# A change to a kernel

A Trainium2 kernel in raw Bass. Each change is traced through the code before it is run; then its result is given, and at the end why.

## The kernel

This version passes the check below. Parts that the changes do not touch are left out, as marked.

~~~python
from contextlib import ExitStack
import concourse.bass as bass
from concourse import mybir
F32 = mybir.dt.float32
BF16 = mybir.dt.bfloat16
# ... lines 6 to 13 stand in the diff
EPS = 1e-5
BIG = 3.0e38
NPROJ = 1288
class Engine:
    def __init__(self, sem):
        self.sem, self.n, self.q, self.met = sem, 0, [], {}
    def wait(self, tokens):
        for sem, value in tokens:
            if self.met.get(id(sem), 0) < value:
                self.met[id(sem)] = value
                self.q.append(lambda e, s=sem, v=value: e.wait_ge(s, v))
    def op(self, fn, *tokens):
        self.wait(tokens)
        self.n += 1
        self.q.append(lambda e: fn(e).then_inc(self.sem, 1))
        return (self.sem, self.n)
# ... lines 30 to 32 left out
class Banks:
    def __init__(self, tiles):
        self.idle = [(t, None) for t in tiles]
    def take(self):
        tile, token = self.idle.pop(0)
        return tile, ([token] if token else [])
    def give(self, tile, token):
        self.idle.append((tile, token))
class Slots:
    def __init__(self, tiles):
        self.tiles, self.free = tiles, [[] for _ in tiles]
    def __getitem__(self, i):
        return self.tiles[i % len(self.tiles)]
    def readers(self, i):
        return self.free[i % len(self.tiles)]
    def read_by(self, i, tokens):
        self.free[i % len(self.tiles)] = list(tokens)
def merge(streams, weights):
    done = [0] * len(streams)
    live = [s is not None for s in streams]
    while any(live):
        i = min((k for k in range(len(streams)) if live[k]), key=lambda k: (done[k] + 0.5) / weights[k])
        try:
            next(streams[i])
            done[i] += 1
        except StopIteration:
            live[i] = False
    return done
def program(nc, a):
    with ExitStack() as ctx:
        def sb(name, shape, dt=F32):
            return ctx.enter_context(nc.sbuf_tensor(name, shape, dt))
        def sem(name):
            return ctx.enter_context(nc.semaphore(name))
        def slots(name, n, shape, dt=F32):
            return Slots([sb(f"{name}{i}", shape, dt) for i in range(n)])
        PE, DV, AC, GP, SP = (Engine(sem(f"s_{n}")) for n in ("pe", "dve", "act", "pool", "sp"))
        banks = Banks([ctx.enter_context(nc.psum_tensor(f"bank{i}", [128, 512], F32)) for i in range(8)])
        dma_sems = {}
        def dma(name, out, in_, *tokens):
            if name not in dma_sems:
                dma_sems[name] = [sem("d_" + name), 0]
            rec = dma_sems[name]
            SP.wait(tokens)
            if rec[1]:
                SP.wait([(rec[0], rec[1])])
            rec[1] += 16
            SP.q.append(lambda e, s=rec[0]: e.dma_start(out, in_).then_inc(s, 16))
            return (rec[0], rec[1])
        ident = sb("ident", [128, 128])
        id8 = sb("id8", [128, 8, 128])
# ... lines 84 to 92 left out
        win = sb("win", [128, 2, NPROJ])
        wout = sb("wout", [128, 4, 256])
        pc = sb("pc", [128, 20])
        cw = sb("cw", [128, 6, 5])
        gam = sb("gam", [128, 256])
        bet = sb("bet", [128, 256])
        h8 = sb("h8", [128, 3, 8])
        negA = sb("negA", [128, 8])
# ... lines 101 to 108 left out
        mhalf = sb("mhalf", [128, 1])
        kb = sb("kb", [128, 2, 2])
        bq1 = sb("bq1", [128, 2])
# ... lines 112 to 154 stand in the diff
            return v.rearrange("(a n) -> a n", a=1).to_broadcast([128, n])
        consts = dma("c_id", ident[:, :], a["ident"])
        t_sel = dma("c_sel", sel[:, :], a["sel"])
# ... lines 158 to 161 left out
        t_w = [dma("w_" + n, t[:, :, :], a[n]) for n, t in
               (("wq", wq), ("wk", wk), ("wv", wv), ("wk1", wk1))]
        loads = {}
# ... lines 165 to 170 left out
        t_h8 = dma("c_h8", h8[:, :, :], a["heads"].rearrange("a (b c) -> a b c", b=3).to_broadcast([128, 3, 8]))
# ... lines 172 to 180 left out
        t_mh = GP.op(lambda e: e.memset(mhalf[:, :], -0.5))
        t_pad = []
        for i in range(2):
# ... lines 184 to 190 stand in the diff
        t_kb = DV.op(lambda e: e.tensor_scalar(kb[:, 0, :], pc[:, 2:4], par[:, 0:1], None, ALU.mult), t_pc, t_par)
        t_k1 = DV.op(lambda e: e.tensor_scalar(s0[:, 0:1], par[:, 0:1], -BIG, None, ALU.mult), t_par)
        t_kb1 = DV.op(lambda e: e.tensor_scalar(kb[:, 1, :], pc[:, 2:4], s0[:, 0:1], None, ALU.add), t_k1)
# ... lines 194 to 211 left out
        for k in range(2):
            ins = ((0, 512, 0.5), (512, NPROJ, 1.0))
            for lo, hi, c in ins:
                t_wz = GP.op(lambda e, k=k, lo=lo, hi=hi, c=c: e.tensor_scalar(
                    win[:, k, lo:hi], win[:, k, lo:hi], pc[:, 4 + k:5 + k], c, ALU.mult, ALU.mult), t_win, t_pc)
        for k in range(4):
            t_wo2 = GP.op(lambda e, k=k: e.tensor_scalar(
                wout[:, k, :], wout[:, k, :], pc[:, 6 + k:7 + k], None, ALU.mult), t_wout, t_pc)
        t_cw2 = GP.op(lambda e: e.tensor_scalar(cw[:, :, :], cw[:, :, :], 0.5, None, ALU.mult), t_cw)
        bk, w = banks.take()
# ... lines 222 to 231 left out
        t_ea = AC.op(lambda e: e.activation(negA[:, :], h8[:, 1, :], ACT.Exp), t_h8)
        t_nA = DV.op(lambda e: e.tensor_scalar(negA[:, :], negA[:, :], -1.0, None, ALU.mult), t_ea)
        tok = {}
# ... lines 235 to 241 stand in the diff
            for i in range(n):
                t = PE.op(lambda e, i=i: e.transpose(bk[:, col + i * 128:col + (i + 1) * 128], src(i), ident[:, :]),
                          *tokens, consts)
            return t
        def softmax_part(bk, t_s, ring, n, st, scale, tokens, mcol):
            P = ring[n]
            v = bk[:, :].rearrange("p (i k) -> p i k", i=4)
            mx = st[:, mcol:mcol + 4]
            t_m = DV.op(lambda e: e.tensor_reduce(mx, v, AX_X, ALU.max), t_s, *tokens)
            t_d = DV.op(lambda e: e.tensor_tensor(P[:, :, :], v, mx.unsqueeze(2).to_broadcast([128, 4, 128]),
                                                  ALU.subtract), t_m, *ring.readers(n))
            banks.give(bk, t_d)
            t_e = AC.op(lambda e: e.activation(P[:, :, :], P[:, :, :], ACT.Exp, scale=scale), t_d)
            return t_e
        def layer_stats(src, st, c, token, *more):
            t = DV.op(lambda e: e.bn_stats(st[:, c + 2:c + 8], src), token, *more)
            t = DV.op(lambda e: e.bn_aggr(st[:, c:c + 2], st[:, c + 2:c + 8]), t)
# ... lines 259 to 270 stand in the diff
            xT.read_by(g, [t])
# ... lines 272 to 278 stand in the diff
                                                                 ALU.add, ALU.max), t_k, t_kb1, *KT.readers(g))
                banks.give(bk, t_k2)
# ... lines 281 to 287 stand in the diff
                banks.give(bk, t_k1)
                yield
            t_v = []
            for b in range(NB):
# ... lines 292 to 300 left out
                t_v.append(AC.op(lambda e, bk=bk, b=b: e.activation(
                    V1[g][:, b, :, 0:32], bk[:, 256:512].rearrange("p (h d) -> p h d", h=8), ACT.Copy),
                    t, *V1.readers(g)))
                banks.give(bk, t_v[-1])
# ... lines 305 to 317 stand in the diff
                    bk, free = banks.take()
                    r = slice(32 * j, 32 * j + 32)
                    for m in range(2):
                        t_s = PE.op(lambda e, bk=bk, m=m, b=b, r=r: e.matmul(
                            bk[:, m * 256:(m + 1) * 256], QT[g][r, m, b * 128:(b + 1) * 128], KT[g][r, m, b, :, :],
                            start=True, stop=True), t_q, t_k, t_k2, *free)
                    ns = g * NB + b
# ... lines 325 to 336 stand in the diff
                            "p (i k) -> p i k", i=4)), t, *PTA.readers(n))
                    else:
# ... lines 339 to 349 stand in the diff
                    for q in range(4):
# ... lines 351 to 357 stand in the diff
                        ns = g * NB + b
                        st = sta[ns]
                        ov = o[:, 0:272].rearrange("p (h d) -> p h d", h=16)
# ... lines 361 to 371 left out
                        x2 = X2[g][:, b, :]
# ... lines 373 to 381 left out
                    yield
            QT.read_by(g, [t_s])
            KT.read_by(g, [t_s])
# ... lines 385 to 611 stand in the diff
                    for q in range(4):
                        b, m = 2 * p + q // 2, q % 2
                        tt = slice(b * 128, (b + 1) * 128)
                        t_s = PE.op(lambda e, bk=bk, q=q, m=m, tt=tt, r=r: e.matmul(
                            bk[:, q * 128:(q + 1) * 128], Q1T[g][r, m, tt], K1T[g][r, m, tt],
                            start=(q == 0), stop=False), t_q, t_k1, *free)
                    t_s = PE.op(lambda e, bk=bk, r3=r3: e.matmul(bk[:, :], onesb[r3, :], maskb[r3, :, :].rearrange(
                        "p a k -> p (a k)"), start=False, stop=True), t_mb, t_ones)
# ... lines 620 to 639 stand in the diff
                        b, m = 2 * p + q // 2, q % 2
                        hd = 4 * m + j
# ... lines 642 to 648 stand in the diff
                    if j == 3:
# ... lines 650 to 656 stand in the diff
                            t = DV.op(lambda e, rc=rc, ov=ov: e.reciprocal(rc.unsqueeze(2), ov[:, :, 32:33]),
                                      t_last)
# ... lines 659 to 665 stand in the diff
                            t = turns(bt, lambda i, ns=ns: oc[ns][:, i * 128:(i + 1) * 128], 0, 2, t, *free)
                            oc.read_by(ns, [t])
                            t = AC.op(lambda e, bt=bt, ns=ns: e.activation(OT[ns][:, :, :], bt[:, 0:256].rearrange(
# ... lines 669 to 671 left out
                            bo, free = banks.take()
# ... lines 673 to 677 left out
                            yield
                            t = DV.op(lambda e, bo=bo, ns=ns, b=b: e.tensor_tensor(
# ... lines 680 to 686 stand in the diff
            Q1T.read_by(g, [t_s])
# ... lines 688 to 698 stand in the diff
        block.vector(DV.run)
        block.scalar(AC.run)
# ... lines 701 to 747 left out
~~~

## The check

Each version is built for the chip and then run in the instruction-level simulator with its race detector on. The run must end, and the outputs must be finite and agree with the reference within bounds. A version can fail by a data race, a semaphore race, a deadlock, NaN or inf, wrong values, a read of memory that it has not written, or a refusal by the build. The simulator fills memory that was never written with NaN and refuses most reads of bytes that still belong to an earlier tile.

## Change 1, to the kernel above

~~~diff
--- before.py
+++ after.py
@@ -6,8 +6,8 @@
 ALU = mybir.AluOpType
 ACT = mybir.ActivationFunctionType
 AX_X = mybir.AxisListType.X
-NG = 16
-NB = 4
+NG = 32
+NB = 2
 S = 128
 D = 256
 T = NB * S
@@ -112,43 +112,44 @@
         xT = slots("xT", 1, [128, 2, T])
         cT = slots("cT", 1, [128, 2, T])
         xt = slots("xt", 2, [128, NB, D])
-        QT = slots("QT", 1, [128, 2, T])
-        KT = slots("KT", 1, [128, 2, NB, 2, 128])
+        QT = slots("QT", 2, [128, 2, T])
+        KT = slots("KT", 2, [128, 2, NB, 2, 128])
         V0 = slots("V0", 2, [128, NB, 16, 17])
-        K1T = slots("K1T", 3, [128, 2, T])
-        V1 = slots("V1", 3, [128, NB, 8, 33])
-        PA = slots("PA", 2, [128, 4, 128])
+        K1T = slots("K1T", 6, [128, 2, T])
+        V1 = slots("V1", 6, [128, NB, 8, 33])
+        PA = slots("PA", 3, [128, 4, 128])
         PTA = slots("PTA", 2, [128, 4, 128])
-        PC_ = slots("PC", 2, [128, 4, 128])
+        PC_ = slots("PC", 3, [128, 4, 128])
         PTC = slots("PTC", 2, [128, 4, 128])
-        X2 = slots("X2", 3, [128, NB, D])
+        X2 = slots("X2", 5, [128, NB, D])
         sta = slots("sta", 4, [128, 48])
         stb = slots("stb", 4, [128, 16])
+        stn = slots("stn", 4, [128, 1])
         stc = slots("stc", 4, [128, 32])
         xa = slots("xa", 2, [128, 256])
         xn = slots("xn", 2, [128, 256])
-        xnT = slots("xnT", 1, [128, 2, T])
+        xnT = slots("xnT", 2, [128, 2, T])
         XP = slots("XP", 2, [128, NB, 131])
-        ACC = slots("ACC", 2, [128, NB, 128])
-        XC = slots("XC", 1, [128, 6, T])
+        ACC = slots("ACC", 3, [128, NB, 128])
+        XC = slots("XC", 2, [128, 6, T])
         SZ = slots("SZ", 2, [128, 512])
-        dts = sb("dts", [128, 8, 32])
-        dtt = slots("dtt", 2, [128, 32])
-        decT = slots("decT", 2, [32, 128])
+        dts = sb("dts", [128, 8, 8 * NB])
+        dtt = slots("dtt", 3, [128, 8 * NB])
+        decT = slots("decT", 2, [8 * NB, 128])
         DB = slots("DB", 2, [128, 1024])
         L = slots("L", 2, [128, 8, 128])
         XH = slots("XH", 1, [128, 512])
-        DX = slots("DX", 1, [128, 512])
+        DX = slots("DX", 2, [128, 512])
         Y = slots("Y", 2, [128, 512])
-        UT = slots("UT", 1, [128, 4, 128])
+        UT = slots("UT", 2, [128, 4, 128])
         xh = slots("xh", 2, [128, 256])
-        HT = slots("HT", 1, [128, 2, T])
-        Q1T = slots("Q1T", 1, [128, 2, T])
+        HT = slots("HT", 2, [128, 2, T])
+        Q1T = slots("Q1T", 2, [128, 2, T])
         oc = slots("oc", 2, [128, 256])
         OT = slots("OT", 1, [128, 2, 128])
-        res = slots("res", 1, [128, 256])
+        res = slots("res", 2, [128, 256])
         junk = sb("junk", [128, 512], BF16)
-        scratch = nc.dram_tensor("dec_scratch", [NG, 4 * 8 * 128], F32, kind="Internal").ap()
+        scratch = nc.dram_tensor("dec_scratch", [NG, NB * 8 * 128], F32, kind="Internal").ap()
         s0, s1, s2 = UT[0][:, 0:2, :], UT[0][:, 2, :].bitcast(BF16), Y[0][:, 0:256]
         s0 = s0.rearrange("p a b -> p (a b)")
         def bcast(v, n):
@@ -184,7 +185,7 @@
             t_pad.append(GP.op(lambda e, i=i: e.memset(XP[i][:, :, 0:3], 0.0)))
             t_pad.append(GP.op(lambda e, i=i: e.memset(decT[i][:, 0:1], 0.0)))
             t_pad.append(GP.op(lambda e, i=i: e.memset(V0[i][:, :, :, 16:17], 1.0)))
-        for i in range(3):
+        for i in range(6):
             t_pad.append(GP.op(lambda e, i=i: e.memset(V1[i][:, :, :, 32:33], 1.0)))
         t_id8 = [GP.op(lambda e, h=h: e.tensor_copy(id8[:, h, :], ident[:, :]), consts) for h in range(8)][-1]
         t_sq = DV.op(lambda e: e.tensor_scalar(sq[:, :], mi[:, :], 0.0, 0.25, ALU.not_equal, ALU.mult), t_mi)
@@ -235,7 +236,7 @@
         def project(w_ap, src, m, *tokens):
             bk, free = banks.take()
             for k in range(2):
-                t = PE.op(lambda e, k=k: e.matmul(bk[:, :], w_ap[:, k, m * 128:(m + 1) * 128], src[:, k, :],
+                t = PE.op(lambda e, k=k: e.matmul(bk[:, 0:T], w_ap[:, k, m * 128:(m + 1) * 128], src[:, k, :],
                                                   start=(k == 0), stop=(k == 1)), *tokens, *free)
             return bk, t
         def turns(bk, src, col, n, *tokens):
@@ -259,12 +260,12 @@
             t = GP.op(lambda e: e.tensor_scalar(st[:, c + 1:c + 2], st[:, c + 1:c + 2], EPS, None, ALU.add), t)
             return GP.op(lambda e: e.tensor_tensor(st[:, c + 1:c + 2], st[:, c + 1:c + 2], mhalf[:, :], ALU.pow), t, t_mh)
         qa = [0]
-        def stream_a(g):
-            t_x, t_c, t_xt = (loads[n, g] for n in ("xT", "cT", "xt"))
+        def stream_a1(g):
+            t_x, t_c = (loads[n, g] for n in ("xT", "cT"))
             readers_q, readers_k = [], []
             for m in range(2):
                 bk, t = project(wq, xT[g], m, t_x, t_w[0])
-                t_q = AC.op(lambda e, m=m, bk=bk: e.activation(QT[g][:, m, :], bk[:, :], ACT.Relu, bias=pc[:, m:m + 1]),
+                t_q = AC.op(lambda e, m=m, bk=bk: e.activation(QT[g][:, m, :], bk[:, 0:T], ACT.Relu, bias=pc[:, m:m + 1]),
                             t, t_pc, *QT.readers(g))
                 banks.give(bk, t_q)
                 yield
@@ -272,7 +273,7 @@
             load("xT", xT, g + 1)
             for m in range(2):
                 bk, t = project(wk, cT[g], m, t_c, t_w[1])
-                v = bk[:, :].rearrange("p (b k) -> p b k", b=NB)
+                v = bk[:, 0:T].rearrange("p (b k) -> p b k", b=NB)
                 t_k = AC.op(lambda e, m=m, v=v: e.activation(KT[g][:, m, :, 0, :], v, ACT.Relu, bias=kb[:, 0, m:m + 1],
                                                              scale=par[:, 0:1]), t, t_kb, t_par, *KT.readers(g))
                 t_k2 = DV.op(lambda e, m=m, v=v: e.tensor_scalar(KT[g][:, m, :, 1, :], v, kb[:, 1, m:m + 1], 0.0,
@@ -281,7 +282,7 @@
                 yield
             for m in range(2):
                 bk, t = project(wk1, cT[g], m, t_c, t_w[3])
-                v = bk[:, :].rearrange("p (b k) -> p b k", b=NB)
+                v = bk[:, 0:T].rearrange("p (b k) -> p b k", b=NB)
                 t_k1 = DV.op(lambda e, m=m, v=v: e.tensor_tensor(
                     K1T[g][:, m, :].rearrange("p (b k) -> p b k", b=NB), v,
                     keep[:, :].unsqueeze(1).to_broadcast([128, NB, 128]), ALU.mult), t, t_keep, *K1T.readers(g))
@@ -305,13 +306,17 @@
                 yield
             cT.read_by(g, [t])
             load("cT", cT, g + 1)
+            tok["ctx", g] = (t_k1, t_v)
+            tok["qkv", g] = (t_q, t_k, t_k2, t_v)
+        def stream_a2(g):
+            t_q, t_k, t_k2, t_v = tok["qkv", g]
+            t_xt = loads["xt", g]
             load("xt", xt, g + 1)
-            tok["ctx", g] = (t_k1, t_v)
             units = [(b, j) for b in range(NB) for j in range(4)]
             exp_t, pt_t, av = {}, {}, {}
             N = len(units)
             t_last = None
-            for i in range(N + 2):
+            for i in range(N + 3):
                 if i < N:
                     b, j = units[i]
                     n = qa[0] + i
@@ -325,12 +330,12 @@
                     exp_t[i] = softmax_part(bk, t_s, PA, n, sta[ns], sq[:, ns:ns + 1],
                                             [t_sq, *(sta.readers(ns) if j == 0 else [])], 4 * j)
                     yield
-                if 1 <= i <= N:
-                    b, j = units[i - 1]
-                    n = qa[0] + i - 1
+                if 2 <= i < N + 2:
+                    b, j = units[i - 2]
+                    n = qa[0] + i - 2
                     bk, free = banks.take()
                     P = PA[n]
-                    t = turns(bk, lambda q, P=P: P[:, q, :], 0, 4, exp_t[i - 1], *free)
+                    t = turns(bk, lambda q, P=P: P[:, q, :], 0, 4, exp_t[i - 2], *free)
                     PA.read_by(n, [t])
                     if (i % 4) == 0:
                         t = DV.op(lambda e, bk=bk, n=n: e.tensor_copy(PTA[n][:, :, :], bk[:, :].rearrange(
@@ -339,11 +344,11 @@
                         t = AC.op(lambda e, bk=bk, n=n: e.activation(PTA[n][:, :, :], bk[:, :].rearrange(
                             "p (i k) -> p i k", i=4), ACT.Copy), t, *PTA.readers(n))
                     banks.give(bk, t)
-                    pt_t[i - 1] = t
+                    pt_t[i - 2] = t
                     yield
-                if 2 <= i:
-                    b, j = units[i - 2]
-                    n = qa[0] + i - 2
+                if 3 <= i:
+                    b, j = units[i - 3]
+                    n = qa[0] + i - 3
                     if j == 0:
                         av[b] = banks.take()
                     o, free = av[b]
@@ -351,7 +356,7 @@
                         hd = (q // 2) * 8 + 2 * j + q % 2
                         t = PE.op(lambda e, o=o, n=n, q=q, b=b, hd=hd: e.matmul(
                             o[:, hd * 17:hd * 17 + 17], PTA[n][:, q, :], V0[g][:, b, hd, :], start=True, stop=True),
-                            pt_t[i - 2], t_v[b], *free)
+                            pt_t[i - 3], t_v[b], *free)
                     PTA.read_by(n, [t])
                     t_last = t
                     if j == 3:
@@ -385,227 +390,269 @@
             V0.read_by(g, [t_last])
             xt.read_by(g, [t_xr])
             qa[0] += N
-        def stream_b(g):
-            t_n = []
-            bk = None
+        def stream_b1(g):
+            t_r = []
             for b in range(NB):
                 ns = g * NB + b
-                st = stb[ns]
                 x2 = X2[g][:, b, :]
-                t = AC.op(lambda e, x2=x2, st=st: e.activation(junk[:, 0:256], x2, ACT.Square, scale=1.0 / 16,
-                                                               accum_out=st[:, 0:1]),
-                          tok["x2", g, b], (AC.sem, AC.n), *stb.readers(ns))
-                t = GP.op(lambda e, st=st: e.tensor_scalar(st[:, 0:1], st[:, 0:1], EPS, None, ALU.add), t)
-                t = GP.op(lambda e, st=st: e.tensor_tensor(st[:, 0:1], st[:, 0:1], mhalf[:, :], ALU.pow), t, t_mh)
-                yield
-                t = DV.op(lambda e, st=st, x2=x2, ns=ns: e.tensor_scalar(xn[ns][:, :], x2, st[:, 0:1], None, ALU.mult),
-                          t, *xn.readers(ns))
-                if b % 2 == 0:
-                    bk, free = banks.take()
-                t = turns(bk, lambda i, ns=ns: xn[ns][:, i * 128:(i + 1) * 128], (b % 2) * 256, 2, t, *free)
-                xn.read_by(ns, [t])
-                if b % 2:
-                    v = bk[:, :].rearrange("p (b k t) -> p k b t", b=2, k=2)
-                    o = xnT[g][:, :, (b - 1) * 128:(b + 1) * 128].rearrange("p k (b t) -> p k b t", b=2)
-                    for k in range(2):
-                        t = AC.op(lambda e, v=v, o=o, k=k: e.activation(o[:, k], v[:, k], ACT.Copy), t, *xnT.readers(g))
-                    banks.give(bk, t)
-                    t_n.append(t)
-                yield
+                t = AC.op(lambda e, x2=x2, ns=ns: e.activation(junk[:, 0:256], x2, ACT.Square, scale=1.0 / 16,
+                                                               accum_out=stn[ns][:, 0:1]),
+                          tok["x2", g, b], (AC.sem, AC.n), *stn.readers(ns))
+                t = GP.op(lambda e, ns=ns: e.tensor_scalar(stn[ns][:, :], stn[ns][:, :], EPS, None, ALU.add), t)
+                t_r.append(GP.op(lambda e, ns=ns: e.tensor_tensor(stn[ns][:, :], stn[ns][:, :], mhalf[:, :], ALU.pow),
+                                 t, t_mh))
+                yield
+            t_n = []
+            for b in range(NB):
+                ns = g * NB + b
+                t = DV.op(lambda e, ns=ns, b=b: e.tensor_scalar(xn[ns][:, :], X2[g][:, b, :], stn[ns][:, 0:1], None,
+                                                                ALU.mult), t_r[b], *xn.readers(ns))
+                stn.read_by(ns, [t])
+                t_n.append(t)
+            yield
+            yield
             bk, free = banks.take()
             for b in range(NB):
-                for k in range(2):
-                    t = PE.op(lambda e, bk=bk, k=k, b=b: e.matmul(
-                        bk[:, b * 8:b * 8 + 8], xnT[g][:, k, b * 128:(b + 1) * 128], win[:, k, 1280:1288],
-                        start=(k == 0), stop=(k == 1)), *t_n, t_wz, *free)
+                ns = g * NB + b
+                t = turns(bk, lambda i, ns=ns: xn[ns][:, i * 128:(i + 1) * 128], b * 256, 2, t_n[b], *free)
+                xn.read_by(ns, [t])
+            v = bk[:, :].rearrange("p (b k t) -> p k b t", b=NB, k=2)
+            o = xnT[g][:, :, :].rearrange("p k (b t) -> p k b t", b=NB)
+            for k in range(2):
+                t = AC.op(lambda e, v=v, o=o, k=k: e.activation(o[:, k], v[:, k], ACT.Copy), t, *xnT.readers(g))
+            banks.give(bk, t)
+            t_n = t
+            tok["xnT", g] = t
+            yield
+            yield
             d = [dts[:, i, :] for i in range(8)]
             dt = dtt[g][:, :]
             v4 = lambda x: x.rearrange("p (b h) -> p b h", b=NB)
             bc = lambda x: x.unsqueeze(1).to_broadcast([128, NB, 8])
-            t = DV.op(lambda e: e.tensor_tensor(v4(d[0]), v4(bk[:, 0:32]), bc(h8[:, 0, :]), ALU.add), t, t_h8,
-                      (GP.sem, GP.n), (AC.sem, AC.n))
-            banks.give(bk, t)
-            t0 = t
-            t = AC.op(lambda e: e.activation(d[1], d[0], ACT.Abs), t)
-            t = AC.op(lambda e: e.activation(d[1], d[1], ACT.Exp, scale=-1.0), t)
-            t = t_u = DV.op(lambda e: e.tensor_scalar(d[2], d[1], 1.0, None, ALU.add), t)
-            t_l = AC.op(lambda e: e.activation(d[3], d[2], ACT.Ln), t)
-            t = DV.op(lambda e: e.tensor_scalar(d[4], d[2], 1.0, None, ALU.subtract), t)
-            yield
-            t_z = GP.op(lambda e: e.tensor_scalar(d[5], d[4], 0.0, None, ALU.is_equal), t)
-            t = t_g = GP.op(lambda e: e.tensor_tensor(d[5], d[5], d[1], ALU.mult), t_z)
-            t = DV.op(lambda e: e.tensor_scalar(d[4], d[4], 1e-30, None, ALU.max), t_g)
-            t = DV.op(lambda e: e.reciprocal(d[6], d[4]), t)
-            t = DV.op(lambda e: e.tensor_tensor(d[6], d[6], d[1], ALU.mult), t)
-            t = DV.op(lambda e: e.tensor_tensor(d[6], d[6], d[3], ALU.mult), t, t_l)
-            t = DV.op(lambda e: e.tensor_tensor(d[6], d[6], d[5], ALU.add), t)
-            t = t_dt = DV.op(lambda e: e.scalar_tensor_tensor(out=dt, in0=d[0], scalar=0.0, in1=d[6], op0=ALU.max,
+            def steps():
+                bk, free = banks.take()
+                for b in range(NB):
+                    for k in range(2):
+                        t = PE.op(lambda e, bk=bk, k=k, b=b: e.matmul(
+                            bk[:, b * 8:b * 8 + 8], xnT[g][:, k, b * 128:(b + 1) * 128], win[:, k, 1280:1288],
+                            start=(k == 0), stop=(k == 1)), t_n, t_wz, *free)
+                t = DV.op(lambda e: e.tensor_tensor(v4(d[0]), v4(bk[:, 0:8 * NB]), bc(h8[:, 0, :]), ALU.add), t, t_h8,
+                          *tok.get("dts", []))
+                banks.give(bk, t)
+                yield
+                t = AC.op(lambda e: e.activation(d[1], d[0], ACT.Abs), t)
+                t_e = AC.op(lambda e: e.activation(d[1], d[1], ACT.Exp, scale=-1.0), t)
+                yield
+                t_w = DV.op(lambda e: e.tensor_scalar(d[2], d[1], 1.0, None, ALU.add), t_e)
+                t_w1 = DV.op(lambda e: e.tensor_scalar(d[4], d[2], 1.0, None, ALU.subtract), t_w)
+                yield
+                t_l = AC.op(lambda e: e.activation(d[3], d[2], ACT.Ln), t_w)
+                t = GP.op(lambda e: e.tensor_scalar(d[5], d[4], 0.0, None, ALU.is_equal), t_w1)
+                t_g = GP.op(lambda e: e.tensor_tensor(d[5], d[5], d[1], ALU.mult), t)
+                yield
+                t = DV.op(lambda e: e.tensor_scalar(d[4], d[4], 1e-30, None, ALU.max), t_g)
+                t = DV.op(lambda e: e.reciprocal(d[6], d[4]), t)
+                t = DV.op(lambda e: e.tensor_tensor(d[6], d[6], d[1], ALU.mult), t)
+                t = DV.op(lambda e: e.tensor_tensor(d[6], d[6], d[3], ALU.mult), t, t_l)
+                t = DV.op(lambda e: e.tensor_tensor(d[6], d[6], d[5], ALU.add), t)
+                t_dt = DV.op(lambda e: e.scalar_tensor_tensor(out=dt, in0=d[0], scalar=0.0, in1=d[6], op0=ALU.max,
                                                               op1=ALU.add), t, *dtt.readers(g))
-            t = DV.op(lambda e: e.tensor_tensor(v4(d[7]), v4(dt), bc(negA[:, :]), ALU.mult), t, t_nA)
-            t = AC.op(lambda e: e.activation(d[7], d[7], ACT.Exp), t)
-            bk, free = banks.take()
-            t = PE.op(lambda e, bk=bk: e.transpose(bk[0:32, 0:128], d[7], ident[:, :]), t, *free)
-            t = DV.op(lambda e, bk=bk: e.tensor_copy(decT[g][:, 1:128], bk[0:32, 1:128]), t, *decT.readers(g), *t_pad)
-            banks.give(bk, t)
-            yield
-            t = dma("scr", scratch[g].rearrange("(p t) -> p t", p=32), decT[g][:, :], t)
-            decT.read_by(g, [t])
-            t_scr = t
-            t_db = {}
-            def fetch(b):
-                ns = g * NB + b
-                t_db[b] = dma(f"db{ns % 2}", DB[ns][:, :], scratch[g, b * 1024:(b + 1) * 1024].rearrange(
-                    "(a n) -> a n", a=1).to_broadcast([128, 1024]), t_scr, *DB.readers(ns))
-            fetch(0)
-            fetch(1)
-            for c in range(6):
-                n = g * 6 + c
-                bk, t = project(win[:, :, 512:1280], xnT[g], c, *t_n, t_wz)
-                v = bk[:, :].rearrange("p (b t) -> p b t", b=NB)
-                t1 = AC.op(lambda e, v=v, n=n: e.activation(XP[n][:, :, 3:131], v, ACT.Copy), t, *t_pad, *XP.readers(n))
-                t2 = AC.op(lambda e, v=v, n=n, c=c: e.activation(ACC[n][:, :, :], v, ACT.Identity, bias=cw[:, c, 4:5],
-                                                                 scale=cw[:, c, 3:4]), t, t_cw2, *ACC.readers(n))
-                banks.give(bk, t2)
-                yield
-                xc = XC[g][:, c, :].rearrange("p (b t) -> p b t", b=NB)
-                t = t2
-                for k in range(3):
-                    if c % 3:
-                        t3 = GP.op(lambda e, k=k, n=n, c=c, xc=xc: e.tensor_scalar(
-                            xc, XP[n][:, :, k:k + 128], cw[:, c, k:k + 1], None, ALU.mult),
-                            t1, t_cw2, *([t] if k else []), *XC.readers(g))
-                        t = GP.op(lambda e, n=n, xc=xc: e.tensor_tensor(ACC[n][:, :, :], ACC[n][:, :, :], xc, ALU.add),
-                                  t3, t)
-                    else:
-                        t = DV.op(lambda e, k=k, n=n, c=c: e.scalar_tensor_tensor(
-                            out=ACC[n][:, :, :], in0=XP[n][:, :, k:k + 128], scalar=cw[:, c, k:k + 1],
-                            in1=ACC[n][:, :, :], op0=ALU.mult, op1=ALU.add), t, t1, t_cw2)
-                XP.read_by(n, [t])
-                yield
-                t = AC.op(lambda e, n=n, xc=xc: e.activation(xc, ACC[n][:, :, :], ACT.Tanh), t, *XC.readers(g))
-                t = GP.op(lambda e, n=n, xc=xc: e.tensor_tensor(xc, xc, ACC[n][:, :, :], ALU.mult), t)
-                t_xc = GP.op(lambda e, n=n, xc=xc: e.tensor_tensor(xc, xc, ACC[n][:, :, :], ALU.add), t)
-                ACC.read_by(n, [t_xc])
-                yield
-            hb = None
+                tok["dt", g] = t_dt
+                t = DV.op(lambda e: e.tensor_tensor(v4(d[7]), v4(dt), bc(negA[:, :]), ALU.mult), t_dt, t_nA)
+                yield
+                t_a = AC.op(lambda e: e.activation(d[7], d[7], ACT.Exp), t)
+                yield
+                yield
+                bd, free = banks.take()
+                t = PE.op(lambda e: e.transpose(bd[0:8 * NB, 0:128], d[7], ident[:, :]), t_a, *free)
+                tok["dts"] = [t, t_dt]
+                t = DV.op(lambda e: e.tensor_copy(decT[g][:, 1:128], bd[0:8 * NB, 1:128]), t, *decT.readers(g),
+                          *t_pad)
+                banks.give(bd, t)
+                t = dma(f"scr{g % 2}", scratch[g].rearrange("(p t) -> p t", p=8 * NB), decT[g][:, :], t)
+                decT.read_by(g, [t])
+                tok["scr", g] = t
+            ds = steps()
+            acc_t = {}
+            for i in range(8):
+                next(ds, None)
+                if i < 6:
+                    n, c = g * 6 + i, i
+                    bk, t = project(win[:, :, 512:1280], xnT[g], c, t_n, t_wz)
+                    v = bk[:, 0:T].rearrange("p (b t) -> p b t", b=NB)
+                    t1 = AC.op(lambda e, v=v, n=n: e.activation(XP[n][:, :, 3:131], v, ACT.Copy), t, *t_pad,
+                               *XP.readers(n))
+                    t2 = AC.op(lambda e, v=v, n=n, c=c: e.activation(
+                        ACC[n][:, :, :], v, ACT.Identity, bias=cw[:, c, 4:5], scale=cw[:, c, 3:4]),
+                        t, t_cw2, *ACC.readers(n))
+                    banks.give(bk, t2)
+                    xc = XC[g][:, c, :].rearrange("p (b t) -> p b t", b=NB)
+                    t = t2
+                    for k in range(3):
+                        if c % 3:
+                            t3 = GP.op(lambda e, k=k, n=n, c=c, xc=xc: e.tensor_scalar(
+                                xc, XP[n][:, :, k:k + 128], cw[:, c, k:k + 1], None, ALU.mult),
+                                t1, t_cw2, *([t] if k else []), *XC.readers(g))
+                            t = GP.op(lambda e, n=n, xc=xc: e.tensor_tensor(ACC[n][:, :, :], ACC[n][:, :, :], xc,
+                                                                            ALU.add), t3, t)
+                        else:
+                            t = DV.op(lambda e, k=k, n=n, c=c: e.scalar_tensor_tensor(
+                                out=ACC[n][:, :, :], in0=XP[n][:, :, k:k + 128], scalar=cw[:, c, k:k + 1],
+                                in1=ACC[n][:, :, :], op0=ALU.mult, op1=ALU.add), t, t1, t_cw2)
+                    XP.read_by(n, [t])
+                    acc_t[i] = t
+                    yield
+                if i >= 2:
+                    n, c = g * 6 + i - 2, i - 2
+                    xc = XC[g][:, c, :].rearrange("p (b t) -> p b t", b=NB)
+                    t = AC.op(lambda e, n=n, xc=xc: e.activation(xc, ACC[n][:, :, :], ACT.Tanh), acc_t[i - 2],
+                              *XC.readers(g))
+                    t = GP.op(lambda e, n=n, xc=xc: e.tensor_tensor(xc, xc, ACC[n][:, :, :], ALU.mult), t)
+                    t_xc = GP.op(lambda e, n=n, xc=xc: e.tensor_tensor(xc, xc, ACC[n][:, :, :], ALU.add), t)
+                    ACC.read_by(n, [t_xc])
+                    yield
+            for _ in ds:
+                yield
+            tok["xc", g] = t_xc
+        t_db = {}
+        def fetch(ns):
+            g, b = ns // NB, ns % NB
+            t_db[ns] = dma(f"db{ns % 2}", DB[ns][:, :], scratch[g, b * 1024:(b + 1) * 1024].rearrange(
+                "(a n) -> a n", a=1).to_broadcast([128, 1024]), tok["scr", g], *DB.readers(ns))
+        hv = lambda x: x.rearrange("p (h d) -> p h d", h=8)
+        def first_half(ns):
+            g, b = ns // NB, ns % NB
+            t_xc, t_dt = tok["xc", g], tok["dt", g]
+            ts = slice(b * 128, (b + 1) * 128)
+            if ns not in t_db:
+                fetch(ns)
+            bx, free = banks.take()
+            t_x = turns(bx, lambda i: XC[g][:, i, ts], 0, 4, t_xc, *free)
+            t = AC.op(lambda e: e.activation(XH[ns][:, :], bx[:, :], ACT.Copy), t_x, *XH.readers(ns))
+            banks.give(bx, t)
+            t_dx = GP.op(lambda e: e.tensor_tensor(
+                hv(DX[ns][:, :]), hv(XH[ns][:, :]),
+                h8[:, 2, :].unsqueeze(2).to_broadcast([128, 8, 64]), ALU.mult), t, *DX.readers(ns))
+            t_xd = GP.op(lambda e: e.tensor_tensor(
+                hv(XH[ns][:, :]), hv(XH[ns][:, :]),
+                dtt[g][:, b * 8:b * 8 + 8].unsqueeze(2).to_broadcast([128, 8, 64]), ALU.mult), t_dx, t_dt)
+            t_l = DV.op(lambda e: e.tensor_tensor_scan(
+                L[ns][:, :, :].rearrange("p h t -> p (h t)"), DB[ns][:, :],
+                id8[:, :, :].rearrange("p h t -> p (h t)"), 0.0, ALU.mult, ALU.add),
+                t_db[ns], t_id8, *L.readers(ns))
+            DB.read_by(ns, [t_l])
+            yield
+            bg, free = banks.take()
+            t_gm = PE.op(lambda e: e.matmul(bg[:, 0:128], XC[g][:, 4, ts], XC[g][:, 5, ts],
+                                            start=True, stop=True), t_xc, *free)
+            t_m = DV.op(lambda e: e.tensor_tensor(
+                L[ns][:, :, :], L[ns][:, :, :], bg[:, 0:128].unsqueeze(1).to_broadcast([128, 8, 128]), ALU.mult),
+                t_l, t_gm)
+            banks.give(bg, t_m)
+            if b == NB - 1:
+                XC.read_by(g, [t_gm])
+            yield
+            bz, free = banks.take()
+            for k in range(2):
+                t_x = PE.op(lambda e, k=k: e.matmul(bz[:, :], xnT[g][:, k, ts], win[:, k, 0:512],
+                                                    start=(k == 0), stop=(k == 1)), tok["xnT", g], *free)
+            if b == NB - 1:
+                xnT.read_by(g, [t_x])
+            t = AC.op(lambda e: e.activation(SZ[ns][:, :], bz[:, :], ACT.Tanh), t_x, *SZ.readers(ns))
+            t_sz = DV.op(lambda e: e.scalar_tensor_tensor(
+                out=SZ[ns][:, :], in0=SZ[ns][:, :], scalar=1.0, in1=bz[:, :], op0=ALU.add, op1=ALU.mult), t)
+            banks.give(bz, t_sz)
+            yield
+            yield
+            yield
+            by, free = banks.take()
+            for h in range(8):
+                t = PE.op(lambda e, h=h: e.matmul(
+                    by[:, h * 64:h * 64 + 64], L[ns][:, h, :], XH[ns][:, h * 64:h * 64 + 64],
+                    start=True, stop=True), t_m, t_xd, *free)
+            L.read_by(ns, [t])
+            XH.read_by(ns, [t])
+            dtt.read_by(g, [t_xd])
+            if ("scr", (ns + 1) // NB) in tok:
+                fetch(ns + 1)
+            t = DV.op(lambda e: e.tensor_tensor(Y[ns][:, :], by[:, :], DX[ns][:, :], ALU.add),
+                      t, t_dx, *Y.readers(ns))
+            DX.read_by(ns, [t])
+            banks.give(by, t)
+            t = GP.op(lambda e: e.tensor_tensor(Y[ns][:, :], Y[ns][:, :], SZ[ns][:, :], ALU.mult), t, t_sz)
+            SZ.read_by(ns, [t])
+            tok["y", ns] = t
+        def second_half(ns):
+            g, b = ns // NB, ns % NB
+            st = stb[ns]
+            t_y = tok["y", ns]
+            t = t_sqr = AC.op(lambda e: e.activation(junk[:, :], Y[ns][:, :], ACT.Square, accum_out=st[:, 1:2]),
+                              t_y, (AC.sem, AC.n), *stb.readers(ns))
+            t = GP.op(lambda e: e.tensor_scalar(st[:, 1:2], st[:, 1:2], 1.0 / 512, EPS, ALU.mult, ALU.add), t)
+            t_r2 = GP.op(lambda e: e.tensor_tensor(st[:, 1:2], st[:, 1:2], mhalf[:, :], ALU.pow), t)
+            bu, free = banks.take()
+            t = turns(bu, lambda i: Y[ns][:, i * 128:(i + 1) * 128], 0, 4, t_y, *free)
+            Y.read_by(ns, [t, t_sqr])
+            t = AC.op(lambda e: e.activation(UT[ns][:, :, :], bu[:, :].rearrange(
+                "p (k t) -> p k t", k=4), ACT.Copy), t, *UT.readers(ns))
+            banks.give(bu, t)
+            yield
+            yield
+            bo, free = banks.take()
+            for k in range(4):
+                t = PE.op(lambda e, k=k: e.matmul(bo[:, 0:256], UT[ns][:, k, :], wout[:, k, :],
+                                                  start=(k == 0), stop=(k == 3)), t, t_wo2, *free)
+            UT.read_by(ns, [t])
+            hh = X2[g][:, b, :]
+            t = DV.op(lambda e: e.scalar_tensor_tensor(
+                out=hh, in0=bo[:, 0:256], scalar=st[:, 1:2], in1=X2[g][:, b, :], op0=ALU.mult, op1=ALU.add),
+                t, t_r2)
+            banks.give(bo, t)
+            t = layer_stats(hh, st, 2, t)
+            yield
+            t = DV.op(lambda e: e.tensor_scalar(
+                xh[ns][:, :], hh, st[:, 2:3], st[:, 3:4], ALU.subtract, ALU.mult), t, *xh.readers(ns))
+            stb.read_by(ns, [t])
+            yield
+            yield
+            hb, free = banks.take()
+            t = turns(hb, lambda i: xh[ns][:, i * 128:(i + 1) * 128], 0, 2, t, *free)
+            xh.read_by(ns, [t])
+            t = AC.op(lambda e: e.activation(HT[g][:, :, b * 128:(b + 1) * 128], hb[:, 0:256].rearrange(
+                "p (k t) -> p k t", k=2), ACT.Copy), t, *HT.readers(g))
+            banks.give(hb, t)
+            tok["h", g] = t
+        def stream_b2(g):
             for b in range(NB):
                 ns = g * NB + b
-                st = stb[ns]
-                ts = slice(b * 128, (b + 1) * 128)
-                bz, free = banks.take()
-                for k in range(2):
-                    t_x = PE.op(lambda e, bz=bz, k=k, ts=ts: e.matmul(bz[:, :], xnT[g][:, k, ts], win[:, k, 0:512],
-                                                                      start=(k == 0), stop=(k == 1)), *free)
-                xnT.read_by(g, [t_x])
-                t = AC.op(lambda e, bz=bz, ns=ns: e.activation(SZ[ns][:, :], bz[:, :], ACT.Tanh), t_x, *SZ.readers(ns))
-                t_sz = DV.op(lambda e, bz=bz, ns=ns: e.scalar_tensor_tensor(
-                    out=SZ[ns][:, :], in0=SZ[ns][:, :], scalar=1.0, in1=bz[:, :], op0=ALU.add, op1=ALU.mult), t)
-                banks.give(bz, t_sz)
-                yield
-                bg, free = banks.take()
-                t_gm = PE.op(lambda e, bg=bg, ts=ts: e.matmul(bg[:, 0:128], XC[g][:, 4, ts], XC[g][:, 5, ts],
-                                                              start=True, stop=True), t_xc, *free)
-                bx, free = banks.take()
-                t_x = turns(bx, lambda i, ts=ts: XC[g][:, i, ts], 0, 4, t_xc, *free)
-                t_l = DV.op(lambda e, ns=ns: e.tensor_tensor_scan(
-                    L[ns][:, :, :].rearrange("p h t -> p (h t)"), DB[ns][:, :],
-                    id8[:, :, :].rearrange("p h t -> p (h t)"), 0.0, ALU.mult, ALU.add),
-                    t_db[b], t_id8, *L.readers(ns))
-                DB.read_by(ns, [t_l])
-                if b + 2 < NB:
-                    fetch(b + 2)
-                t = AC.op(lambda e, bx=bx, ns=ns: e.activation(XH[ns][:, :], bx[:, :], ACT.Copy), t_x, *XH.readers(ns))
-                banks.give(bx, t)
-                yield
-                hv = lambda x: x.rearrange("p (h d) -> p h d", h=8)
-                t_dx = GP.op(lambda e, ns=ns: e.tensor_tensor(
-                    hv(DX[ns][:, :]), hv(XH[ns][:, :]),
-                    h8[:, 2, :].unsqueeze(2).to_broadcast([128, 8, 64]), ALU.mult), t, *DX.readers(ns))
-                t_xd = GP.op(lambda e, ns=ns, b=b: e.tensor_tensor(
-                    hv(XH[ns][:, :]), hv(XH[ns][:, :]),
-                    dtt[g][:, b * 8:b * 8 + 8].unsqueeze(2).to_broadcast([128, 8, 64]), ALU.mult), t_dx, t_dt)
-                t_m = DV.op(lambda e, ns=ns, bg=bg: e.tensor_tensor(
-                    L[ns][:, :, :], L[ns][:, :, :], bg[:, 0:128].unsqueeze(1).to_broadcast([128, 8, 128]), ALU.mult),
-                    t_l, t_gm)
-                banks.give(bg, t_m)
-                yield
-                by, free = banks.take()
-                for h in range(8):
-                    t = PE.op(lambda e, by=by, ns=ns, h=h: e.matmul(
-                        by[:, h * 64:h * 64 + 64], L[ns][:, h, :], XH[ns][:, h * 64:h * 64 + 64],
-                        start=True, stop=True), t_m, t_xd, *free)
-                L.read_by(ns, [t])
-                XH.read_by(ns, [t])
-                yield
-                t = DV.op(lambda e, by=by, ns=ns: e.tensor_tensor(Y[ns][:, :], by[:, :], DX[ns][:, :], ALU.add),
-                          t, t_dx, *Y.readers(ns))
-                DX.read_by(ns, [t])
-                banks.give(by, t)
-                t = GP.op(lambda e, ns=ns, b=b: e.tensor_tensor(Y[ns][:, :], Y[ns][:, :], SZ[ns][:, :], ALU.mult),
-                          t, t_sz)
-                SZ.read_by(ns, [t])
-                t_y = t
-                yield
-                t = t_sqr = AC.op(lambda e, ns=ns, st=st: e.activation(junk[:, :], Y[ns][:, :], ACT.Square,
-                                                               accum_out=st[:, 1:2]), t_y, (AC.sem, AC.n))
-                t = GP.op(lambda e, st=st: e.tensor_scalar(st[:, 1:2], st[:, 1:2], 1.0 / 512, EPS, ALU.mult,
-                                                           ALU.add), t)
-                t_r2 = GP.op(lambda e, st=st: e.tensor_tensor(st[:, 1:2], st[:, 1:2], mhalf[:, :], ALU.pow), t)
-                bu, free = banks.take()
-                t = turns(bu, lambda i, ns=ns: Y[ns][:, i * 128:(i + 1) * 128], 0, 4, t_y, *free)
-                Y.read_by(ns, [t, t_sqr])
-                t = AC.op(lambda e, bu=bu, ns=ns: e.activation(UT[ns][:, :, :], bu[:, :].rearrange(
-                    "p (k t) -> p k t", k=4), ACT.Copy), t, *UT.readers(ns))
-                banks.give(bu, t)
-                yield
-                bo, free = banks.take()
-                for k in range(4):
-                    t = PE.op(lambda e, bo=bo, ns=ns, k=k: e.matmul(bo[:, 0:256], UT[ns][:, k, :], wout[:, k, :],
-                                                                    start=(k == 0), stop=(k == 3)), t, t_wo2, *free)
-                UT.read_by(ns, [t])
-                yield
-                hh = X2[g][:, b, :]
-                t = DV.op(lambda e, bo=bo, st=st, hh=hh, b=b: e.scalar_tensor_tensor(
-                    out=hh, in0=bo[:, 0:256], scalar=st[:, 1:2], in1=X2[g][:, b, :], op0=ALU.mult, op1=ALU.add),
-                    t, t_r2)
-                banks.give(bo, t)
-                t = layer_stats(hh, st, 2, t)
-                yield
-                t = DV.op(lambda e, ns=ns, hh=hh, st=st: e.tensor_scalar(
-                    xh[ns][:, :], hh, st[:, 2:3], st[:, 3:4], ALU.subtract, ALU.mult), t, *xh.readers(ns))
-                stb.read_by(ns, [t])
-                if b % 2 == 0:
-                    hb, hfree = banks.take()
-                t = turns(hb, lambda i, ns=ns: xh[ns][:, i * 128:(i + 1) * 128], (b % 2) * 256, 2, t, *hfree)
-                xh.read_by(ns, [t])
-                if b % 2:
-                    v = hb[:, :].rearrange("p (b k t) -> p k b t", b=2, k=2)
-                    o = HT[g][:, :, (b - 1) * 128:(b + 1) * 128].rearrange("p k (b t) -> p k b t", b=2)
-                    for k in range(2):
-                        t = AC.op(lambda e, v=v, o=o, k=k: e.activation(o[:, k], v[:, k], ACT.Copy), t, *HT.readers(g))
-                    banks.give(hb, t)
-                tok["h", g] = t
-                yield
-            XC.read_by(g, [t_gm, t_x])
-            dtt.read_by(g, [t_xd])
+                halves = [first_half(ns)] if ns < NG * NB else []
+                if ns >= 1 and ns - 1 < NG * NB:
+                    halves.append(second_half(ns - 1))
+                while halves:
+                    for h in list(halves):
+                        try:
+                            next(h)
+                        except StopIteration:
+                            halves.remove(h)
+                        yield
         qc = [0]
         def stream_c(g):
             t_k1, t_v = tok["ctx", g]
             for m in range(2):
                 bk, t = project(wq1, HT[g], m, tok["h", g], t_wq1s)
-                t_q = AC.op(lambda e, m=m, bk=bk: e.activation(Q1T[g][:, m, :], bk[:, :], ACT.Identity,
+                t_q = AC.op(lambda e, m=m, bk=bk: e.activation(Q1T[g][:, m, :], bk[:, 0:T], ACT.Identity,
                                                                bias=bq1[:, m:m + 1]), t, t_bq1, *Q1T.readers(g))
                 banks.give(bk, t_q)
                 yield
             HT.read_by(g, [t])
-            units = [(p, j) for p in range(2) for j in range(4)]
+            units = [(p, j) for p in range(NB // 2) for j in range(4)]
             exp_t, pt_t, av = {}, {}, {}
             N = len(units)
-            for i in range(N + 2):
+            for i in range(N + 3):
                 if i < N:
                     p, j = units[i]
                     n = qc[0] + i
-                    ns = g * 2 + p
+                    ns = g * (NB // 2) + p
                     bk, free = banks.take()
                     r3 = slice(32 * j, 32 * j + 3)
                     r = slice(32 * j, 32 * j + 32)
@@ -620,20 +667,20 @@
                     exp_t[i] = softmax_part(bk, t_s, PC_, n, stc[ns], 32 ** -0.5,
                                             stc.readers(ns) if j == 0 else [], 4 * j)
                     yield
-                if 1 <= i <= N:
-                    n = qc[0] + i - 1
+                if 2 <= i < N + 2:
+                    n = qc[0] + i - 2
                     bk, free = banks.take()
                     P = PC_[n]
-                    t = turns(bk, lambda q, P=P: P[:, q, :], 0, 4, exp_t[i - 1], *free)
+                    t = turns(bk, lambda q, P=P: P[:, q, :], 0, 4, exp_t[i - 2], *free)
                     PC_.read_by(n, [t])
                     t = AC.op(lambda e, bk=bk, n=n: e.activation(PTC[n][:, :, :], bk[:, :].rearrange(
                         "p (i k) -> p i k", i=4), ACT.Copy), t, *PTC.readers(n))
                     banks.give(bk, t)
-                    pt_t[i - 1] = t
+                    pt_t[i - 2] = t
                     yield
-                if 2 <= i:
-                    p, j = units[i - 2]
-                    n = qc[0] + i - 2
+                if 3 <= i:
+                    p, j = units[i - 3]
+                    n = qc[0] + i - 3
                     if j == 0:
                         av = {b: banks.take() for b in (2 * p, 2 * p + 1)}
                     for q in range(4):
@@ -642,7 +689,7 @@
                         o, free = av[b]
                         t = PE.op(lambda e, o=o, n=n, q=q, b=b, hd=hd: e.matmul(
                             o[:, hd * 33:hd * 33 + 33], PTC[n][:, q, :], V1[g][:, b, hd, :], start=True, stop=True),
-                            pt_t[i - 2], t_v[b], *free)
+                            pt_t[i - 3], t_v[b], *free)
                     PTC.read_by(n, [t])
                     t_last = t
                     yield
@@ -650,7 +697,7 @@
                         for b in (2 * p, 2 * p + 1):
                             ns = g * NB + b
                             o, _ = av[b]
-                            st = stc[g * 2 + p]
+                            st = stc[g * (NB // 2) + p]
                             rc = st[:, 16:24] if b % 2 == 0 else st[:, 24:32]
                             ov = o[:, 0:264].rearrange("p (h d) -> p h d", h=8)
                             xv = oc[ns][:, :].rearrange("p (h d) -> p h d", h=8)
@@ -659,7 +706,7 @@
                             t = DV.op(lambda e, rc=rc, ov=ov, xv=xv: e.tensor_tensor(
                                 xv, ov[:, :, 0:32], rc.unsqueeze(2).to_broadcast([128, 8, 32]), ALU.mult),
                                 t, *oc.readers(ns))
-                            stc.read_by(g * 2 + p, [t])
+                            stc.read_by(g * (NB // 2) + p, [t])
                             banks.give(o, t)
                             yield
                             bt, free = banks.take()
@@ -680,7 +727,7 @@
                                 res[ns][:, :], bo[:, 0:256], X2[g][:, b, :], ALU.add), t, *res.readers(ns))
                             t_h = t
                             banks.give(bo, t)
-                            t = dma(f"out", a["out"][g, :, b, :], res[ns][:, :], t)
+                            t = dma(f"out{ns % 2}", a["out"][g, :, b, :], res[ns][:, :], t)
                             res.read_by(ns, [t])
                             yield
             K1T.read_by(g, [t_s])
@@ -688,11 +735,13 @@
             V1.read_by(g, [t_last])
             X2.read_by(g, [t_h])
             qc[0] += N
-        for step in range(NG + 2):
-            streams = [stream_a(step) if step < NG else None,
-                       stream_b(step - 1) if 0 <= step - 1 < NG else None,
-                       stream_c(step - 2) if 0 <= step - 2 < NG else None]
-            merge(streams, (66, 64, 42))
+        lags = ((stream_a1, 0, 8, NG), (stream_a2, 1, 28, NG), (stream_b1, 2, 18, NG), (stream_b2, 3, 24, NG + 1),
+                (stream_c, 5, 22, NG))
+        for step in range(NG + 5):
+            done = merge([f(step - lag) if 0 <= step - lag < n else None for f, lag, _, n in lags],
+                         [w for _, _, w, _ in lags])
+            if step == 7:
+                print("yields", done)
         SP.wait([(rec[0], rec[1]) for rec in dma_sems.values()])
         block = ctx.enter_context(nc.Block())
         block.tensor(PE.run)
~~~

### Trace

**Step 1. Hunks in order.**
- `NG` 16→32 and `NB` 4→2: T becomes 256, NG*NB stays 64.
- Pools: QT, KT, xnT, XC, DX, UT, HT, Q1T, res get 2 slots; K1T and V1 6; PA, PC, ACC, dtt 3; X2 5; new `stn`; dts, decT, scratch are sized by NB.
- The V1 pad loop goes to 6. `project` and its readers use `bk[:, 0:T]`.
- `stream_a` splits into a1 and a2 through `tok["qkv", g]`; the softmax skew grows by one.
- `stream_b` splits into b1 (norm, dt, conv) and b2 (`first_half`, `second_half`).
- `stream_c`: N=4, new skew, `out{ns%2}`. The driver uses lags 0, 1, 2, 3, 5.

**Step 2. Space.** Per partition, xT, cT, xt, V0, X2, XP, ACC, dts, dtt shrink by 2048+2048+4096+4352+2048+2096+1024+512+64 = 18288 bytes. PA, PC, DX, UT grow 2048 each, res 1024, stn 16: 9232. K1T stays 12288, V1 12672, XC 12288. Usage falls.

**Step 3. Can queues deadlock?** Each token names an operation already appended, and each queue follows the same generation order. A cycle would need a token for a later operation; none can exist. A remaining danger is a token that is stale or a dictionary key not yet set, so lifetimes need checking.

**Step 4. a1 to a2.** a1(g) runs at step g, a2(g) at g+1. QT[s%2] is written at step s; its old reader a2(s-2) ended at s-1 with `QT.read_by(g, [t_s])`. KT and V0 follow the same spacing. K1T and V1 are read by c(g) at g+5 and rewritten at g+6, which six slots allow. X2 is written at g+1, read through g+5, rewritten at g+6: five slots suffice. `load("xt", xt, g + 1)` at a2(g) finds the g-1 reader registered.

**Step 5. Softmax rings.** Score i writes PA[n]; the transpose of i-2 follows in the same trip. At i=3 slot 0 is rewritten, and its reader was registered at i=2. PTA u is written at trip u+2 and read at u+3; u+2 reuses that slot at u+4. At the tail i=N+2, the middle test `i < N + 2` is false and unit N-1 is consumed. PC and PTC follow alike with N=4.

**Step 6. b1 normalisation.** The AC square writes `stn[ns]` after `stn.readers(ns)`; two GP steps chain on it; DV multiplies after `t_r[b]`. `junk` is ordered by `(AC.sem, AC.n)`. Both b fill 256 columns of one bank, and the view with b=2, k=2, t=128 covers 512. The second AC copy waits on the first. xnT[g] is written at g+2, last read in b2 at g+3, and rewritten at g+4 after `xnT.read_by`.

**Step 7. `steps` and dts.** It has seven yields; eight `next` calls run it to the end, so `tok["dt", g]` and `tok["scr", g]` are set within the step. Does dropping the old `(GP.sem, GP.n), (AC.sem, AC.n)` waits expose d? The next group's d[0] waits on `tok["dts"] = [t, t_dt]`. t_dt follows t_l and t_g, and t is the PE read of d[7]; Abs, Ln and the GP writes all follow later DV operations. That closes it. Closures: `bk` is assigned once inside `steps`, and the transpose uses `bd`. Shapes: d[7] is [128,16], so `bd[0:16]` and decT [16,128] agree, and 16*128 = 2048 = NB*8*128.

**Step 8. Conv.** ACC n is written at trip i and freed at i+2; n+3 is written at trip i+3. XP n is released in its own trip, so two slots serve. XC[g] is written at g+2, read at g+3, and its slot is rewritten at g+4. `XC.read_by(g, [t_gm])` omits the turns, but PE issues them before t_gm; the tensor engine page of the Trainium skill states that matmuls complete in program order, and a transpose is a matmul.

**Step 9. DB.** The name `db{ns%2}` matches the slot. fetch(ns+1) takes the DV reader of ns-1, already registered. The guard `("scr", (ns + 1) // NB) in tok` falls back to `if ns not in t_db`. Every fetch waits on the scratch DMA's full token, which is what the DMA page of the Trainium skill demands for a DMA reading another's bytes. At the end ns+1=64 asks for ("scr", 32), which is absent.

**Step 10. b2 order.** Each half takes six calls, so b2 makes 24 yields. For ns=5, first_half(5) writes Y[1], whose reader second_half(3) was registered during ns=4. XH waits on the PE reader of ns-1; L, SZ, DX on ns-2. second_half(2g+1) runs at b=0 of b2(g+1), step g+4. b2(NG) runs second_half(63), then an empty list.

**Step 11. HT, a close case.** c(g) reads HT[g%2] at step g+5, while b2(g+2) in that same step writes the slot from second_half(2(g+2)) at b=1. Is `HT.readers` stale there? c reaches `HT.read_by` on its third call, key 2.5/22 = 0.11. The HT write is at about b2's 24th call, key 23.5/24 = 0.98. The read is registered first and the copy waits for it. The other slot, written earlier in that step for g+1, is not c(g)'s. `tok["h", g]` was last set at g+4.

**Step 12. Banks.** a1, b1 and b2 give each bank before a yield. a2 keeps one `av` bank; c keeps two, then one plus `bo`. With transients the total stays under eight, so `idle.pop(0)` finds one. `bz` is read by AC then by DV waiting on it, so no collision; the KT bank's DV read waits on t_k.

**Step 13. c and padding.** `stc[g * (NB // 2) + p]` matches the `ns` used for scores. res has two slots, with a semaphore per slot. XP, decT and V0 still have the two slots that are memset; V1's six ones-columns are filled by `range(6)`. GP's read of h8 is ordered through d[0], which waits on t_h8. UT[0] and Y[0] as setup scratch are first reused at step 3, behind long chains through DV.

**Step 14. Left out.** The host packing, `load` and the shape of `maskb` are unseen; nothing printed shows them tied to NB=4.

**Step 15. Weighing.** No printed place leads to a failure. The riskiest access is the HT rewrite beside c's read, closed by `HT.read_by(g, [t])` being generated early in that step. The forecast is a pass, with the unseen packing and mask shapes as the residual doubt.

Verdict before the run: it passes the check (chance of passing: 85 in 100).

### Result

The version passed the check.

## Why change 1 passed

A near version failed with a data race:

~~~text
PsumBankConflict: PSUM bank conflict (core 0): PE WRITE(bank6) and the earlier DVE READ(bank6) both use PSUM bank 6, partitions 0-31, and nothing orders them: the earlier instruction is DVE instruction #85 and engine PE is only synchronized with DVE instructions through #84.
Prior Instruction I-9927 : DVE TensorTensor wait:S[d_c_h8]>=16 out=[dt.float32@dts_set:[[128, 128], [1, 16]]] in=[dt.float32@bank6_set:[[512, 128], [1, 16]], dt.float32@h8_set:[[24, 128], [0, 2], [1, 8]]] op=AluOpType.add  update:S[s_dve]++1
[cut]
~~~

From that version to this one:

~~~diff
--- before.py
+++ after.py
@@ -464,10 +464,10 @@
                 yield
                 yield
-                bk, free = banks.take()
-                t = PE.op(lambda e: e.transpose(bk[0:8 * NB, 0:128], d[7], ident[:, :]), t_a, *free)
+                bd, free = banks.take()
+                t = PE.op(lambda e: e.transpose(bd[0:8 * NB, 0:128], d[7], ident[:, :]), t_a, *free)
                 tok["dts"] = [t, t_dt]
-                t = DV.op(lambda e: e.tensor_copy(decT[g][:, 1:128], bk[0:8 * NB, 1:128]), t, *decT.readers(g),
+                t = DV.op(lambda e: e.tensor_copy(decT[g][:, 1:128], bd[0:8 * NB, 1:128]), t, *decT.readers(g),
                           *t_pad)
-                banks.give(bk, t)
+                banks.give(bd, t)
                 t = dma(f"scr{g % 2}", scratch[g].rearrange("(p t) -> p t", p=8 * NB), decT[g][:, :], t)
                 decT.read_by(g, [t])
@@ -736,5 +736,5 @@
             X2.read_by(g, [t_h])
             qc[0] += N
-        lags = ((stream_a1, 0, 8, NG), (stream_a2, 1, 34, NG), (stream_b1, 2, 18, NG), (stream_b2, 3, 28, NG + 1),
+        lags = ((stream_a1, 0, 8, NG), (stream_a2, 1, 28, NG), (stream_b1, 2, 18, NG), (stream_b2, 3, 24, NG + 1),
                 (stream_c, 5, 22, NG))
         for step in range(NG + 5):
~~~

Every queued operation is a lambda that runs only when its queue is replayed, so a variable the lambda does not bind as a default is read at its final value. The place most exposed is `steps`. Its addition `lambda e: e.tensor_tensor(v4(d[0]), v4(bk[:, 0:8 * NB]), ...)` leaves `bk` unbound, whereas the matmuls before it carry `bk=bk`. The line that keeps this right is `bd, free = banks.take()`: with the second bank under its own name, `bk` still names the bank the matmuls wrote.

The near version took the second bank as `bk`. The message's prior instruction, DVE #85, is that addition: its inputs are 16 columns of bank6 and h8, its output is dts. It therefore read the bank taken later for the transpose, while its token had been handed to the first bank by `banks.give(bk, t)` before the rebinding. A PE writer of bank 6 thus had nothing making it wait for #85; the message says PE was synchronized only through #84. The PE instruction is cut; likely it is another taker of that bank, since the transpose waits on `t_a`, which follows #85 through the chain over d.

Late binding comes from the code. The bank rule comes from the message, and the PSUM page of the Trainium skill supports it. The weights in the other hunk touch no bank name.

The trace in hindsight. Step 7 decided it: "`bk` is assigned once inside `steps`, and the transpose uses `bd`" is exactly the difference from the near version, though the late reading of `bk` is left unsaid. Recounted: 18288 and 9232 bytes, seven yields in `steps`, 24 yields in a full `stream_b2`, keys 2.5/22 and 23.5/24 all hold. Step 14 rested on left-out lines (packing, `load`, `maskb`), as did parts of steps 4 and 12, where the `V0` write, the X2 write's waits and the release of the `av` bank in `stream_a2` are not printed. The pass settles those doubts for the simulator; no chip run is shown.

To carry over. When a change moves deferred lambdas into a generator that takes more than one PSUM bank, check that every bank name a lambda does not bind as a default is assigned only once in that scope.
